# A change to a kernel

A Trainium2 kernel in Tile for eight cores. Each change is traced through the code before it is run; then its result is given, and at the end why.

## The inputs

From the reference program:

~~~python
kernel_name = 'mk_conv_seq_d1_conv_nchw512_a78a9c'
_drawn_inputs = setup_float32
def setup_float32(seed: int = 0):
    np.random.seed(seed)
    _w = jnp.asarray
    def _rec_inputs():
        import jax
        import jax.numpy as jnp
        _gk = jax.random.key(0)
        x = -0.000125 + 0.9999 * jax.random.normal(jax.random.fold_in(_gk, 1), (4, 512, 128, 128), jnp.float32)
        return x
    x = _rec_inputs()
    def _L0_conv_setup():
        import jax, jax.numpy as jnp
        import numpy as np
        B, C, H, W = (4, 512, 128, 128)
        CQ = C // 8
        key = jax.random.key(0)
        ks = jax.random.split(key, 8)
        s = 0.05
        return {'x': jax.random.normal(ks[0], (B, C, H, W), jnp.float32), 'Wq': jax.random.normal(ks[1], (CQ, C), jnp.float32) * s, 'bq': jax.random.normal(ks[2], (CQ,), jnp.float32) * s, 'Wk': jax.random.normal(ks[3], (CQ, C), jnp.float32) * s, 'bk': jax.random.normal(ks[4], (CQ,), jnp.float32) * s, 'Wv': jax.random.normal(ks[5], (C, C), jnp.float32) * s, 'bv': jax.random.normal(ks[6], (C,), jnp.float32) * s, 'gamma': jax.random.uniform(ks[7], (1,), jnp.float32)}
    _L0_conv_all = _L0_conv_setup()
    _L0_conv_in = {k: v for k, v in _L0_conv_all.items() if k in ('Wq', 'bq', 'Wk', 'bk', 'Wv', 'bv', 'gamma', )}
    del _L0_conv_all
    return {
        "x": x,
        "L0_conv_Wq": _L0_conv_in["Wq"],
        "L0_conv_bq": _L0_conv_in["bq"],
        "L0_conv_Wk": _L0_conv_in["Wk"],
        "L0_conv_bk": _L0_conv_in["bk"],
        "L0_conv_Wv": _L0_conv_in["Wv"],
        "L0_conv_bv": _L0_conv_in["bv"],
        "L0_conv_gamma": _L0_conv_in["gamma"],
    }
def setup_float32(seed=0):
    import zlib
    import numpy as np
    out = dict(_drawn_inputs(seed))
    spreads = {}
    factors = {}
    for name, (base, spread) in spreads.items():
        noise = np.random.default_rng([zlib.crc32(name.encode()), seed]).standard_normal(out[name].shape)
        drawn = base * np.exp(spread * noise) if base else spread * noise
        out[name] = jnp.asarray(drawn.astype(out[name].dtype))
    for name, factor in factors.items():
        out[name] = (out[name] * factor).astype(out[name].dtype)
    return out
def setup_inputs():
    return {k: jnp.asarray(v).astype(jnp.bfloat16) for k, v in setup_float32(0).items()}
~~~

## The kernel

This version passes the check below.

~~~python
from concourse import bass, mybir
from concourse.libnrt import logical_to_physical_core_id, get_dma_mask_from_physical, PhysicalAddress
from concourse.masks import make_identity
BF = mybir.dt.bfloat16
F32 = mybir.dt.float32
ACTF = mybir.ActivationFunctionType
ALU = mybir.AluOpType
AX = mybir.AxisListType
GROUPS = [list(range(8))]
P = 128
def input_shard_spec():
    return {"x": (None, None, ("core_a", "core_b", "hbm"), None)}
def kernel(tc, ins, outs):
    nc = tc.nc
    x, out = ins["x"], outs[0]
    pid = nc.sync.partition_id()
    behind = []
    def in_turn(cc):
        if behind:
            tc.add_manual_dep(cc.barrier_signals[0], behind[-1].name, mybir.DependencyInfo(
                mybir.DependencyClass.NoSync, mybir.DependencyReason.DATA), reason="collectives in turn")
    def turn_over():
        behind.append(next(i for i in reversed(nc.cur_bb.bb.instructions) if i.engine == mybir.EngineType.Pool))
    def gather(land, z, stream):
        with tc.collective(replica_groups=GROUPS, shared_outs=[land], shared_ins=[z], sems=2,
                           stream=stream, alternate_barrier_sems=True) as cc:
            in_turn(cc)
            arrived, sent = cc.sems
            for arm in tc.SwitchCoreId([mybir.EngineType.Pool], n=256):
                r = arm.logical % 8
                me = arm.pa.phys
                to = logical_to_physical_core_id(arm.logical - r, arm.node_id_4) % 128
                if r == 0:
                    cc.wait_entry_barrier(synchronizes=[])
                    cc.wait_inc(arrived, 7 * 8, acquire=[land])
                else:
                    pa = PhysicalAddress.from_phys(to)
                    cc.remote_dma(land[:, r - 1], z, remote_sem=arrived, local_sem=sent, pid=pa.pnc, routing_id=pa.rid,
                                  dma_engine_mask=route(me, to))
                    cc.wait_inc(sent, 8, acquire=[], acquire_for_writing=[z])
        turn_over()
    def after(d, e, why):
        tc.add_manual_dep(d.ins, e.ins.name, mybir.DependencyInfo(
            mybir.DependencyClass.Sync, mybir.DependencyReason.DATA), reason=why)
    def route(a, b):
        m = get_dma_mask_from_physical(a, b)
        while m.bit_count() > 8:
            m &= m - 1
        return m
    def alltoall(stream, *moves):
        k = len(moves)
        dsts, srcs = [m[0] for m in moves], [m[1] for m in moves]
        swap = [len(d.shape) == 3 and d.shape[1] == 16 for d in dsts]
        pushed = nc.gpsimd.remote_dma_broadcast_local_sem_inc
        made = {}
        with tc.collective(replica_groups=GROUPS, shared_outs=dsts, shared_ins=srcs, sems=k + 3, stream=stream,
                           alternate_barrier_sems=True) as cc:
            in_turn(cc)
            landed, (done, sent, extra) = cc.sems[:k], cc.sems[k:k + 3]
            def transfers(m, to, mask, pnc, at):
                key = (m, to, mask, pnc, at.phys)
                if key in made:
                    return made[key]
                d, s, _ = moves[m]
                engines = [e for e in range(16) if mask >> e & 1]
                def piece(a, b):
                    dst = bass.Dst(b, rid=at.rid, pnc=at.pnc, write_sem=landed[m].sem)
                    return [bass.Src(a, pnc=pnc, read_sem=done.sem)], [dst]
                if swap[m]:
                    calls = []
                    for half in range(2):
                        lists = [[] for _ in engines]
                        for i in range(16):
                            p = 16 * to + i
                            lists[i % len(engines)] += [piece(s[p:p + 1, j], d[j:j + 1, i]) for j in range(8 * half, 8 * half + 8)]
                        calls.append([bass.RemoteDMATransfer(dma_engine_mask=1 << e, pieces=l) for e, l in zip(engines, lists)])
                else:
                    calls = [[bass.RemoteDMATransfer(dma_engine_mask=mask, pieces=[
                        piece(s[:, 256 * to:256 * to + 256], d[:, 0:256])])]]
                made[key] = calls
                return calls
            n = [8 * (2 if w else 1) for w in swap]
            for arm in tc.SwitchCoreId([mybir.EngineType.Pool], n=256):
                r = arm.logical % 8
                me = arm.pa.phys
                def phys(s):
                    return logical_to_physical_core_id(arm.logical - r + s, arm.node_id_4) % 128
                if r == 0:
                    cc.wait_entry_barrier(synchronizes=[])
                    for m, d in enumerate(dsts):
                        cc.wait_inc(landed[m], 14 + n[m], acquire=[d])
                    cc.wait_inc(done, 8 * sum(n), acquire=[], acquire_for_writing=srcs)
                else:
                    pa = PhysicalAddress.from_phys(phys(0))
                    mask = route(me, phys(0))
                    for m, (d, s, pat) in enumerate(moves):
                        cc.remote_dma_broadcast_einops(d, s, remote_sem=landed[m], rearrange=pat, local_sem=sent)
                    for m in range(k):
                        for call in transfers(m, r, mask, pa.pnc, arm.pa):
                            cc.remote_dma_fused(call, local_sem=sent)
                        if r == 1:
                            for call in transfers(m, 0, mask, pa.pnc, pa):
                                cc.remote_dma_fused(call, local_sem=extra)
                    for m, d in enumerate(dsts):
                        cc.wait_inc(landed[m], 14 + n[m], acquire=[d])
                    cc.wait_inc(sent, k * pushed + sum(n), acquire=[], acquire_for_writing=srcs)
                    if r == 1:
                        cc.wait_inc(extra, sum(n), acquire=[], acquire_for_writing=srcs)
        turn_over()
    with (
        tc.sbuf_pool(name="const", bufs=1) as cp,
        tc.sbuf_pool(name="xp", bufs=3) as xp,
        tc.sbuf_pool(name="vp", bufs=2) as vp,
        tc.sbuf_pool(name="dbl", bufs=1) as dp,
        tc.sbuf_pool(name="single", bufs=1) as sp,
        tc.sbuf_pool(name="small", bufs=2) as mp,
        tc.sbuf_pool(name="work", bufs=2) as wp,
        tc.sbuf_pool(name="land", bufs=3) as lp,
        tc.psum_pool(name="big", bufs=4) as pb,
        tc.psum_pool(name="pe", bufs=2) as pe,
        tc.psum_pool(name="pt", bufs=2) as pt,
    ):
        xt, vt, vot, oht, pr, pctt = {}, {}, {}, {}, {}, {}
        qks = sp.tile([P, 8, 16, 16], BF, name="qks")
        qkt = sp.tile([P, 2, 8, 16, 16], BF, name="qkt")
        qkc, qrow = qkt[0:64], qkt[64:128, 0].rearrange("p s w h -> p (s w h)")
        z0 = cp.tile([P, 2, 1024], BF, name="z0")
        ident = cp.tile([P, P], BF, name="ident")
        negid = cp.tile([P, P], BF, name="negid")
        wqkT = cp.tile([P, 4, P], BF, name="wqkT")
        wvT = cp.tile([P, 4, 512], BF, name="wvT")
        bqk = cp.tile([P, 1], F32, name="bqk")
        gam = cp.tile([P, 1], F32, name="gam")
        gbv = cp.tile([P, 4], F32, name="gbv")
        bqkb = cp.tile([P, 1], BF, name="bqkb")
        gamb = cp.tile([P, 1], BF, name="gamb")
        bvb = cp.tile([P, 4], BF, name="bvb")
        evacs = {}
        def load_x(b, behind=()):
            t = xp.tile([P, 2, 4, 1024], BF, name="xs")
            for G in range(2):
                for k in range(0, 4, 2):
                    d = nc.sync.dma_start(out=t[:, G, k:k + 2], in_=x[b, k * P:(k + 2) * P, 8 * G:8 * G + 8].rearrange("(k p) h w -> p k (h w)", p=P))
                    if behind:
                        after(d, behind[min(len(behind) - 1, 2 * G + k // 2)], "leave the engines to the exchanges")
            xt[b] = t
        units = [(0, 0, 128), (0, 128, 128), (0, 256, 256)] + [(b, 256 * f, 256) for b in range(1, 4) for f in range(2)]
        stores = []
        with tc.collective(replica_groups=GROUPS, sems=96, stream="ring", alternate_barrier_sems=True) as cc:
            cc.wait_entry_barrier(synchronizes=[])
        sa = vp.tile([P, 2, 16 * P], BF, name="vrow")
        sb = vp.tile([P, 2, 16 * P], BF, name="vrow")
        wqk = sb[:, 0, 0:512]
        wv = sa[:, 0].rearrange("p (m c) -> p m c", m=4)
        nc.scalar.dma_start(out=wqk[0:64], in_=ins["L0_conv_Wq"][:, :])
        nc.scalar.dma_start(out=wqk[64:128], in_=ins["L0_conv_Wk"][:, :])
        load_x(0)
        nc.scalar.dma_start(out=wv, in_=ins["L0_conv_Wv"].rearrange("(m p) c -> p m c", p=P))
        with nc.allow_non_contiguous_dma(reason="small"):
            nc.scalar.dma_start(out=bqkb[0:64], in_=ins["L0_conv_bq"].rearrange("(p o) -> p o", o=1))
            nc.scalar.dma_start(out=bqkb[64:128], in_=ins["L0_conv_bk"].rearrange("(p o) -> p o", o=1))
            nc.scalar.dma_start(out=bvb[:], in_=ins["L0_conv_bv"].rearrange("(m p) -> p m", p=P))
            nc.scalar.dma_start(out=gamb[:], in_=ins["L0_conv_gamma"].rearrange("(p o) -> p o", o=1).broadcast_to([P, 1]))
        make_identity(nc, ident[:])
        nc.vector.tensor_scalar_mul(negid[:], ident[:], -1e30)
        nc.vector.tensor_copy(bqk[:], bqkb[:])
        nc.vector.tensor_copy(gam[:], gamb[:])
        nc.vector.tensor_scalar(gbv[:], bvb[:], gam[:], None, op0=ALU.mult)
        tq = pt.tile([P, 4, P], BF, name="tps")
        for k in range(4):
            nc.tensor.transpose(tq[:, k], wqk[:, k * P:(k + 1) * P], ident[:])
        nc.vector.tensor_copy(wqkT[:], tq[:])
        def prep_wv():
            for k in range(4):
                tv = pt.tile([P, 4, P], BF, name="tps")
                for m in range(4):
                    nc.tensor.transpose(tv[:, m], wv[:, m, k * P:(k + 1) * P], ident[:])
                nc.vector.tensor_copy(wvT[:, k].rearrange("p (m c) -> p m c", m=4), tv[:])
        halves = {}
        def unit_tile(pool, name, u):
            if u == 1:
                t = halves[name]
            else:
                t = halves[name] = pool.tile([P, 2, 16 * P], BF, name=name)
            if u < 2:
                return t[:, u].rearrange("p (h c) -> p h c", h=16)
            return t[:].rearrange("p a f -> p (a f)").rearrange("p (h c) -> p h c", h=16)
        def qk_proj(b):
            xs = xt[b]
            for g in range(4):
                ps = pb.tile([P, 512], F32, name="big")
                for k in range(4):
                    nc.tensor.matmul(ps[:], wqkT[:, k], xs[:, g // 2, k, (g % 2) * 512:(g % 2) * 512 + 512], start=(k == 0), stop=(k == 3))
                nc.scalar.activation(qrow[:, g * 512:(g + 1) * 512], ps[0:64], ACTF.Identity, bias=bqk[0:64])
                nc.scalar.activation(
                    qks[:, :, :, g * 4:(g + 1) * 4].rearrange("p s w h -> p h s w"),
                    ps[:].rearrange("p (h s w) -> p h s w", h=4, s=8), ACTF.Identity, bias=bqk[:])
                if b == 0 and g == 1:
                    prep_wv()
            pr[b] = {}
        def v_proj(u, G):
            b, c0, W = units[u]
            xs, n = xt[b], 512 // W
            if G == 0:
                vt[u] = unit_tile(vp, "vrow", u)
            for hg in range(8 * G // n, 8 * (G + 1) // n):
                ps = pb.tile([P, n, W], F32, name="big")
                for i in range(n):
                    h = n * hg + i
                    for k in range(4):
                        nc.tensor.matmul(ps[:, i], xs[:, h // 8, k, (h % 8) * P:(h % 8 + 1) * P], wvT[:, k, c0:c0 + W],
                                         start=(k == 0), stop=(k == 3))
                if hg % 2 == 0:
                    d = nc.scalar.activation(vt[u][:, n * hg:n * hg + n], ps[:], ACTF.Copy, scale=gam[:])
                else:
                    d = nc.vector.tensor_scalar(vt[u][:, n * hg:n * hg + n], ps[:], gam[:], None, op0=ALU.mult)
                evacs.setdefault(u, []).append(d)
        def mv_qk():
            return [(qkc[:, t].rearrange("p r w h -> p (r w h)"), qks[64 * t:64 * t + 64].rearrange("p r w h -> p (r w h)"),
                     "R p (S e) -> S p (R e)") for t in range(2)]
        def mv_v(u):
            vot[u] = unit_tile(dp, "vo", u)
            return (vot[u], vt[u], "R (S w) h c -> S (R h) w c")
        def mv_o(u):
            oht[u] = unit_tile(dp, "ohr", u)
            return (oht[u], vot[u], "R (S h) w c -> S (R w) h c")
        def mv_st(b):
            sr = mp.tile([P, 16, 4], BF, name="sr")
            pr[b]['sr'] = sr
            return (sr[:], pr[b]['sc'][:], "R (S h) w c -> S (R w) h c")
        def col_weights(b):
            pct = sp.tile([P, 16, P], BF, name="pct")
            sc = mp.tile([P, 16, 4], BF, name="sc")
            lh = mp.tile([P, 16], F32, name="lh")
            nc.vector.memset(sc[:, :, 3:4], 0.0)
            for g in range(4):
                qcg = wp.tile([P, 4, 8, 16], BF, name="qcg")[0:64]
                nc.vector.tensor_copy(qcg, qkc[:, 0, :, 4 * g:4 * g + 4, :].rearrange("p r w h -> p w r h"))
                e = pe.tile([P, 4, P], F32, name="e")
                nc.tensor.matmul(e[:], negid[:], ident[:].unsqueeze(1).broadcast_to([P, 4, P]), start=True, stop=False)
                for i in range(4):
                    w = 4 * g + i
                    nc.tensor.matmul(e[:, i], qcg[:, i].rearrange("p r h -> p (r h)"), qkc[:, 1, :, w, :], start=False, stop=(i == 3))
                nc.vector.tensor_reduce(sc[:, 4 * g:4 * g + 4, 0], e[:], axis=AX.X, op=ALU.max, negate=True)
                pc = wp.tile([P, 4, P], BF, name="pc")
                for i in range(4):
                    w = 4 * g + i
                    nc.scalar.activation(pc[:, i], e[:, i], ACTF.Exp, bias=sc[:, w, 0:1], accum_out=lh[:, w:w + 1])
                tp = pt.tile([P, 4, P], BF, name="tps")
                for i in range(4):
                    nc.tensor.transpose(tp[:, i], pc[:, i], ident[:])
                nc.scalar.copy(pct[:, 4 * g:4 * g + 4], tp[:])
            nc.vector.tensor_copy(sc[:, :, 1], lh[:])
            nc.vector.tensor_tensor(sc[:, :, 2], lh[:], sc[:, :, 1], op=ALU.subtract)
            pr[b]['sc'] = sc
            pctt[b] = pct
        def row_weights(b):
            prow = sp.tile([P, 16, P], BF, name="prow")
            nmw = mp.tile([P, 16], F32, name="nmw")
            lw = mp.tile([P, 16], F32, name="lw")
            for g in range(4):
                e = pe.tile([P, 4, P], F32, name="e")
                for i in range(4):
                    h = 4 * g + i
                    kr = qks[64:128, :, :, h].rearrange("p s w -> p (s w)")
                    nc.tensor.matmul(e[:, i], qrow[:, h * P:(h + 1) * P], kr, start=True, stop=True)
                nc.vector.tensor_reduce(nmw[:, 4 * g:4 * g + 4], e[:], axis=AX.X, op=ALU.max, negate=True)
                for i in range(4):
                    h = 4 * g + i
                    nc.scalar.activation(prow[:, h], e[:, i], ACTF.Exp, bias=nmw[:, h:h + 1], accum_out=lw[:, h:h + 1])
            pr[b].update(prow=prow, nmw=nmw, lw=lw)
        def column(u):
            b, c0, W = units[u]
            pct, vo, n = pctt[b], vot[u], 512 // W
            for wg in range(16 // n):
                ps = pb.tile([P, n, W], F32, name="big")
                for i in range(n):
                    w = n * wg + i
                    nc.tensor.matmul(ps[:, i], pct[:, w], vo[:, w], start=True, stop=True)
                if wg % 4 != 3:
                    nc.scalar.copy(vo[:, n * wg:n * wg + n], ps[:])
                else:
                    nc.vector.tensor_copy(vo[:, n * wg:n * wg + n], ps[:])
        def combine(b):
            sr, prow, nmw, lw = (pr[b][k] for k in ('sr', 'prow', 'nmw', 'lw'))
            lhr = mp.tile([P, 16], F32, name="lhr")
            nm = mp.tile([P, 16], F32, name="nm")
            ab = mp.tile([P, 2, 16], F32, name="ab")
            den = mp.tile([P, 2, 16], F32, name="den")
            rl = mp.tile([P, 16], F32, name="rl")
            nmr = sr[:, :, 0]
            nc.vector.tensor_tensor(lhr[:], sr[:, :, 1], sr[:, :, 2], op=ALU.add)
            nc.vector.tensor_tensor(nm[:], nmr, nmw[:], op=ALU.min)
            nc.vector.tensor_tensor(ab[:, 0], nm[:], nmr, op=ALU.subtract)
            nc.vector.tensor_tensor(ab[:, 1], nm[:], nmw[:], op=ALU.subtract)
            nc.scalar.activation(ab[:], ab[:], ACTF.Exp)
            nc.vector.tensor_tensor(den[:, 0], ab[:, 0], lhr[:], op=ALU.mult)
            nc.vector.tensor_tensor(den[:, 1], ab[:, 1], lw[:], op=ALU.mult)
            nc.vector.tensor_tensor(rl[:], den[:, 0], den[:, 1], op=ALU.add)
            nc.vector.reciprocal(rl[:], rl[:])
            nc.vector.tensor_tensor(ab[:], ab[:], rl[:].unsqueeze(1).broadcast_to([P, 2, 16]), op=ALU.mult)
            dg = sp.tile([P, 16, P], BF, name="dg")
            pr[b].update(ab=ab, dg=dg)
        def mix(b, g):
            prow, ab, dg = (pr[b][k] for k in ('prow', 'ab', 'dg'))
            tp = pt.tile([P, 4, P], BF, name="tps")
            for i in range(4):
                h = 4 * g + i
                nc.vector.tensor_scalar(prow[:, h], prow[:, h], ab[:, 1, h:h + 1], None, op0=ALU.mult)
                nc.vector.tensor_scalar(dg[:, h], ident[:], ab[:, 0, h:h + 1], None, op0=ALU.mult)
                nc.tensor.transpose(tp[:, i], prow[:, h], ident[:])
            nc.scalar.copy(prow[:, 4 * g:4 * g + 4], tp[:])
        def final(u, G):
            b, c0, W = units[u]
            ohr, xs, vrow = oht[u], xt[b], vt[u]
            dg, pwt = pr[b]['dg'], pr[b]['prow']
            for g in (2 * G, 2 * G + 1):
                if c0 == 0:
                    mix(b, g)
            for g in (2 * G, 2 * G + 1):
                for m in range(W // P):
                    ps = pb.tile([P, 512], F32, name="big")
                    for i in range(4):
                        h = 4 * g + i
                        nc.tensor.matmul(ps[:, i * P:(i + 1) * P], vrow[:, h, m * P:(m + 1) * P], pwt[:, h], start=True, stop=False)
                        nc.tensor.matmul(ps[:, i * P:(i + 1) * P], ohr[:, h, m * P:(m + 1) * P], dg[:, h], start=False, stop=True)
                    k = c0 // P + m
                    xv = xs[:, G, k, (g % 2) * 512:(g % 2) * 512 + 512]
                    zv = z0[:, G, (g % 2) * 512:(g % 2) * 512 + 512] if u == 0 else xv
                    nc.vector.scalar_tensor_tensor(zv, ps[:], gbv[:, k:k + 1], xv, op0=ALU.add, op1=ALU.add)
        def emit(u, G):
            b, c0, W = units[u]
            nk = W // P
            zs = z0[:, G:G + 1] if u == 0 else xt[b][:, G, c0 // P:c0 // P + nk]
            land = lp.tile([P, 7, 2048], BF, name="land")[:, :, 0:nk * 1024].rearrange("p r (k f) -> p r k f", k=nk)
            gather(land, zs, f"z{len(stores) // 8 % 3}")
            ov = out[b, c0:c0 + W].rearrange("(k p) h w -> p k (h w)", p=P)
            for r in range(8):
                o = r * 2048 + G * 1024
                d = nc.sync.dma_start(out=ov[:, :, o:o + 1024], in_=zs if r == 0 else land[:, r - 1], cond=(pid == 0), cond_hint=True)
                deep = 3 if nk == 2 else 5
                if len(stores) >= deep:
                    after(d, stores[-deep], "few stores in flight")
                stores.append(d)
        def V(u):
            v_proj(u, 0)
            v_proj(u, 1)
        def F(u):
            final(u, 0)
            final(u, 1)
        qk_proj(0)
        alltoall('q', *mv_qk())
        V(0)
        alltoall('v', mv_v(0))
        v_proj(1, 0)
        col_weights(0)
        column(0)
        alltoall('o', mv_o(0), mv_st(0))
        row_weights(0)
        v_proj(1, 1)
        load_x(1, evacs[1])
        alltoall('v', mv_v(1))
        v_proj(2, 0)
        load_x(2, evacs[2])
        combine(0)
        final(0, 0)
        emit(0, 0)
        final(0, 1)
        emit(0, 1)
        column(1)
        alltoall('o', mv_o(1))
        v_proj(2, 1)
        alltoall('v', mv_v(2))
        F(1)
        emit(1, 0)
        qk_proj(1)
        alltoall('q', *mv_qk())
        emit(1, 1)
        column(2)
        alltoall('o', mv_o(2))
        V(3)
        alltoall('v', mv_v(3))
        col_weights(1)
        F(2)
        emit(2, 0)
        emit(2, 1)
        for b in range(1, 4):
            u = 2 * b + 1
            column(u)
            alltoall('o', mv_o(u), mv_st(b))
            if b > 1:
                emit(u - 1, 1)
            row_weights(b)
            V(u + 1)
            if b == 1:
                load_x(3, evacs[4])
            alltoall('v', mv_v(u + 1))
            if b < 3:
                qk_proj(b + 1)
                alltoall('q', *mv_qk())
            combine(b)
            F(u)
            emit(u, 0)
            column(u + 1)
            alltoall('o', mv_o(u + 1))
            emit(u, 1)
            if b < 3:
                V(u + 2)
                alltoall('v', mv_v(u + 2))
                col_weights(b + 1)
            F(u + 1)
            emit(u + 1, 0)
        emit(8, 1)
~~~

## The check

Each version is built for the chip and then run in the instruction-level simulator with its race detector on. The run must end, and the outputs must be finite and agree with the reference within bounds. A version can fail by a data race, a semaphore race, a deadlock, NaN or inf, wrong values, a read of memory that it has not written, or a refusal by the build. The simulator fills memory that was never written with NaN and refuses most reads of bytes that still belong to an earlier tile. Tile gives a tile its slot at its first write; tiles of one tag take their slots in the order in which the code first writes them, while other ready work may be reordered; a deadlock over slots is found when the kernel is built. The race detector takes semaphore waits and drains, with what follows from them, as order. Queue order serves between TensorE's matmuls and transposes, except in the row-tile case below; on another engine it does not order a compute instruction's write after an earlier compute instruction's read, whatever the distance. It also counts as data races, when nothing orders them, two engines on one PSUM bank and 32-partition quadrant, reads included; two matmuls from different row tiles of one tiling mode into one bank and quadrant; and two Pool instructions in which different Q7 cores both read or both write the same 16 partitions, the cores being counted from each operand's start partition. A wait on an engine's compute instruction covers its earlier compute instructions. Most reads of SBUF or PSUM bytes last written under another tensor's name are refused, padding included.

## Change 1, to the kernel above

~~~diff
--- before.py
+++ after.py
@@ -21,23 +21,30 @@
                 mybir.DependencyClass.NoSync, mybir.DependencyReason.DATA), reason="collectives in turn")
     def turn_over():
         behind.append(next(i for i in reversed(nc.cur_bb.bb.instructions) if i.engine == mybir.EngineType.Pool))
+    def halves_of(land, z):
+        if z.shape[1] == 2:
+            return [(land[:, :, i:i + 1], z[:, i:i + 1]) for i in range(2)]
+        return [(land[:, :, :, 512 * i:512 * i + 512], z[:, :, 512 * i:512 * i + 512]) for i in range(2)]
     def gather(land, z, stream):
-        with tc.collective(replica_groups=GROUPS, shared_outs=[land], shared_ins=[z], sems=2,
+        with tc.collective(replica_groups=GROUPS, shared_outs=[land], shared_ins=[z], sems=3,
                            stream=stream, alternate_barrier_sems=True) as cc:
             in_turn(cc)
-            arrived, sent = cc.sems
+            *arrived, sent = cc.sems
+            parts = halves_of(land, z)
             for arm in tc.SwitchCoreId([mybir.EngineType.Pool], n=256):
                 r = arm.logical % 8
                 me = arm.pa.phys
                 to = logical_to_physical_core_id(arm.logical - r, arm.node_id_4) % 128
                 if r == 0:
                     cc.wait_entry_barrier(synchronizes=[])
-                    cc.wait_inc(arrived, 7 * 8, acquire=[land])
+                    for a, (l, _) in zip(arrived, parts):
+                        cc.wait_inc(a, 7 * 8, acquire=[l])
                 else:
                     pa = PhysicalAddress.from_phys(to)
-                    cc.remote_dma(land[:, r - 1], z, remote_sem=arrived, local_sem=sent, pid=pa.pnc, routing_id=pa.rid,
-                                  dma_engine_mask=route(me, to))
-                    cc.wait_inc(sent, 8, acquire=[], acquire_for_writing=[z])
+                    for a, (l, part) in zip(arrived, parts):
+                        cc.remote_dma(l[:, r - 1], part, remote_sem=a, local_sem=sent, pid=pa.pnc, routing_id=pa.rid,
+                                      dma_engine_mask=route(me, to))
+                    cc.wait_inc(sent, 16, acquire=[], acquire_for_writing=[z])
         turn_over()
     def after(d, e, why):
         tc.add_manual_dep(d.ins, e.ins.name, mybir.DependencyInfo(
@@ -119,6 +126,7 @@
         tc.psum_pool(name="big", bufs=4) as pb,
         tc.psum_pool(name="pe", bufs=2) as pe,
         tc.psum_pool(name="pt", bufs=2) as pt,
+        tc.psum_pool(name="ps1", bufs=1) as ps1,
     ):
         xt, vt, vot, oht, pr, pctt = {}, {}, {}, {}, {}, {}
         qks = sp.tile([P, 8, 16, 16], BF, name="qks")
@@ -126,6 +134,8 @@
         qkc, qrow = qkt[0:64], qkt[64:128, 0].rearrange("p s w h -> p (s w h)")
         z0 = cp.tile([P, 2, 1024], BF, name="z0")
         ident = cp.tile([P, P], BF, name="ident")
+        ones = cp.tile([P, 1], BF, name="ones")
+        blank = cp.tile([P, 512], BF, name="blank")
         negid = cp.tile([P, P], BF, name="negid")
         wqkT = cp.tile([P, 4, P], BF, name="wqkT")
         wvT = cp.tile([P, 4, 512], BF, name="wvT")
@@ -145,7 +155,7 @@
                         after(d, behind[min(len(behind) - 1, 2 * G + k // 2)], "leave the engines to the exchanges")
             xt[b] = t
         units = [(0, 0, 128), (0, 128, 128), (0, 256, 256)] + [(b, 256 * f, 256) for b in range(1, 4) for f in range(2)]
-        stores = []
+        stores, emitted = [], []
         with tc.collective(replica_groups=GROUPS, sems=96, stream="ring", alternate_barrier_sems=True) as cc:
             cc.wait_entry_barrier(synchronizes=[])
         sa = vp.tile([P, 2, 16 * P], BF, name="vrow")
@@ -155,27 +165,32 @@
         nc.scalar.dma_start(out=wqk[0:64], in_=ins["L0_conv_Wq"][:, :])
         nc.scalar.dma_start(out=wqk[64:128], in_=ins["L0_conv_Wk"][:, :])
         load_x(0)
-        nc.scalar.dma_start(out=wv, in_=ins["L0_conv_Wv"].rearrange("(m p) c -> p m c", p=P))
         with nc.allow_non_contiguous_dma(reason="small"):
             nc.scalar.dma_start(out=bqkb[0:64], in_=ins["L0_conv_bq"].rearrange("(p o) -> p o", o=1))
             nc.scalar.dma_start(out=bqkb[64:128], in_=ins["L0_conv_bk"].rearrange("(p o) -> p o", o=1))
+            nc.scalar.dma_start(out=wv, in_=ins["L0_conv_Wv"].rearrange("(m p) c -> p m c", p=P))
+            nc.scalar.dma_start(out=gamb[:], in_=ins["L0_conv_gamma"].rearrange("(p o) -> p o", o=1).broadcast_to([P, 1]))
             nc.scalar.dma_start(out=bvb[:], in_=ins["L0_conv_bv"].rearrange("(m p) -> p m", p=P))
-            nc.scalar.dma_start(out=gamb[:], in_=ins["L0_conv_gamma"].rearrange("(p o) -> p o", o=1).broadcast_to([P, 1]))
         make_identity(nc, ident[:])
         nc.vector.tensor_scalar_mul(negid[:], ident[:], -1e30)
-        nc.vector.tensor_copy(bqk[:], bqkb[:])
-        nc.vector.tensor_copy(gam[:], gamb[:])
-        nc.vector.tensor_scalar(gbv[:], bvb[:], gam[:], None, op0=ALU.mult)
+        nc.vector.memset(ones[:], 1.0)
+        nc.vector.memset(blank[:], 0.0)
+        for i in range(3):
+            warm = pb.tile([P, 512], F32, name="big")
+            for j in range(5):
+                nc.tensor.matmul(warm[:], blank[:, 0:P], blank[:], start=True, stop=True)
         tq = pt.tile([P, 4, P], BF, name="tps")
         for k in range(4):
             nc.tensor.transpose(tq[:, k], wqk[:, k * P:(k + 1) * P], ident[:])
         nc.vector.tensor_copy(wqkT[:], tq[:])
+        nc.vector.tensor_copy(bqk[:], bqkb[:])
         def prep_wv():
             for k in range(4):
                 tv = pt.tile([P, 4, P], BF, name="tps")
                 for m in range(4):
                     nc.tensor.transpose(tv[:, m], wv[:, m, k * P:(k + 1) * P], ident[:])
                 nc.vector.tensor_copy(wvT[:, k].rearrange("p (m c) -> p m c", m=4), tv[:])
+            nc.vector.tensor_copy(gam[:], gamb[:])
         halves = {}
         def unit_tile(pool, name, u):
             if u == 1:
@@ -191,14 +206,17 @@
                 ps = pb.tile([P, 512], F32, name="big")
                 for k in range(4):
                     nc.tensor.matmul(ps[:], wqkT[:, k], xs[:, g // 2, k, (g % 2) * 512:(g % 2) * 512 + 512], start=(k == 0), stop=(k == 3))
-                nc.scalar.activation(qrow[:, g * 512:(g + 1) * 512], ps[0:64], ACTF.Identity, bias=bqk[0:64])
+                if b == 0:
+                    nc.vector.tensor_scalar(qrow[:, g * 512:(g + 1) * 512], ps[0:64], bqk[0:64], None, op0=ALU.add)
+                else:
+                    nc.scalar.activation(qrow[:, g * 512:(g + 1) * 512], ps[0:64], ACTF.Identity, bias=bqk[0:64])
                 nc.scalar.activation(
                     qks[:, :, :, g * 4:(g + 1) * 4].rearrange("p s w h -> p h s w"),
                     ps[:].rearrange("p (h s w) -> p h s w", h=4, s=8), ACTF.Identity, bias=bqk[:])
-                if b == 0 and g == 1:
-                    prep_wv()
+            if b == 0:
+                prep_wv()
             pr[b] = {}
-        def v_proj(u, G):
+        def v_proj(u, G, act=None):
             b, c0, W = units[u]
             xs, n = xt[b], 512 // W
             if G == 0:
@@ -210,7 +228,7 @@
                     for k in range(4):
                         nc.tensor.matmul(ps[:, i], xs[:, h // 8, k, (h % 8) * P:(h % 8 + 1) * P], wvT[:, k, c0:c0 + W],
                                          start=(k == 0), stop=(k == 3))
-                if hg % 2 == 0:
+                if act if act is not None else hg % 2 == 0:
                     d = nc.scalar.activation(vt[u][:, n * hg:n * hg + n], ps[:], ACTF.Copy, scale=gam[:])
                 else:
                     d = nc.vector.tensor_scalar(vt[u][:, n * hg:n * hg + n], ps[:], gam[:], None, op0=ALU.mult)
@@ -231,7 +249,7 @@
         def col_weights(b):
             pct = sp.tile([P, 16, P], BF, name="pct")
             sc = mp.tile([P, 16, 4], BF, name="sc")
-            lh = mp.tile([P, 16], F32, name="lh")
+            lh = ps1.tile([P, 16], F32, name="lh")
             nc.vector.memset(sc[:, :, 3:4], 0.0)
             for g in range(4):
                 qcg = wp.tile([P, 4, 8, 16], BF, name="qcg")[0:64]
@@ -245,11 +263,14 @@
                 pc = wp.tile([P, 4, P], BF, name="pc")
                 for i in range(4):
                     w = 4 * g + i
-                    nc.scalar.activation(pc[:, i], e[:, i], ACTF.Exp, bias=sc[:, w, 0:1], accum_out=lh[:, w:w + 1])
+                    nc.scalar.activation(pc[:, i], e[:, i], ACTF.Exp, bias=sc[:, w, 0:1])
                 tp = pt.tile([P, 4, P], BF, name="tps")
                 for i in range(4):
                     nc.tensor.transpose(tp[:, i], pc[:, i], ident[:])
                 nc.scalar.copy(pct[:, 4 * g:4 * g + 4], tp[:])
+                for i in range(4):
+                    w = 4 * g + i
+                    nc.tensor.matmul(lh[:, w:w + 1], pct[:, w], ones[:], start=True, stop=True)
             nc.vector.tensor_copy(sc[:, :, 1], lh[:])
             nc.vector.tensor_tensor(sc[:, :, 2], lh[:], sc[:, :, 1], op=ALU.subtract)
             pr[b]['sc'] = sc
@@ -307,7 +328,10 @@
             for i in range(4):
                 h = 4 * g + i
                 nc.vector.tensor_scalar(prow[:, h], prow[:, h], ab[:, 1, h:h + 1], None, op0=ALU.mult)
-                nc.vector.tensor_scalar(dg[:, h], ident[:], ab[:, 0, h:h + 1], None, op0=ALU.mult)
+                if b == 0:
+                    nc.scalar.activation(dg[:, h], ident[:], ACTF.Copy, scale=ab[:, 0, h:h + 1])
+                else:
+                    nc.vector.tensor_scalar(dg[:, h], ident[:], ab[:, 0, h:h + 1], None, op0=ALU.mult)
                 nc.tensor.transpose(tp[:, i], prow[:, h], ident[:])
             nc.scalar.copy(prow[:, 4 * g:4 * g + 4], tp[:])
         def final(u, G):
@@ -333,15 +357,22 @@
             nk = W // P
             zs = z0[:, G:G + 1] if u == 0 else xt[b][:, G, c0 // P:c0 // P + nk]
             land = lp.tile([P, 7, 2048], BF, name="land")[:, :, 0:nk * 1024].rearrange("p r (k f) -> p r k f", k=nk)
-            gather(land, zs, f"z{len(stores) // 8 % 3}")
+            gather(land, zs, f"z{len(emitted) % 3}")
             ov = out[b, c0:c0 + W].rearrange("(k p) h w -> p k (h w)", p=P)
-            for r in range(8):
-                o = r * 2048 + G * 1024
-                d = nc.sync.dma_start(out=ov[:, :, o:o + 1024], in_=zs if r == 0 else land[:, r - 1], cond=(pid == 0), cond_hint=True)
-                deep = 3 if nk == 2 else 5
-                if len(stores) >= deep:
-                    after(d, stores[-deep], "few stores in flight")
-                stores.append(d)
+            for i in range(2):
+                for r in range(8):
+                    o = r * 2048 + G * 1024
+                    zr = zs if r == 0 else land[:, r - 1]
+                    if nk == 2:
+                        to, zr = ov[:, i:i + 1, o:o + 1024], zr[:, i:i + 1]
+                    else:
+                        to, zr = ov[:, :, o + 512 * i:o + 512 * i + 512], zr[:, :, 512 * i:512 * i + 512]
+                    d = nc.sync.dma_start(out=to, in_=zr, cond=(pid == 0), cond_hint=True)
+                    deep = 5 if nk == 2 else 8
+                    if len(stores) >= deep:
+                        after(d, stores[-deep], "few stores in flight")
+                    stores.append(d)
+            emitted.append(u)
         def V(u):
             v_proj(u, 0)
             v_proj(u, 1)
@@ -350,17 +381,19 @@
             final(u, 1)
         qk_proj(0)
         alltoall('q', *mv_qk())
-        V(0)
+        v_proj(0, 0, act=False)
+        v_proj(0, 1, act=False)
         alltoall('v', mv_v(0))
-        v_proj(1, 0)
+        row_weights(0)
+        nc.vector.tensor_scalar(gbv[:], bvb[:], gam[:], None, op0=ALU.mult)
+        v_proj(1, 0, act=False)
         col_weights(0)
         column(0)
         alltoall('o', mv_o(0), mv_st(0))
-        row_weights(0)
         v_proj(1, 1)
         load_x(1, evacs[1])
         alltoall('v', mv_v(1))
-        v_proj(2, 0)
+        v_proj(2, 0, act=True)
         load_x(2, evacs[2])
         combine(0)
         final(0, 0)
@@ -373,16 +406,17 @@
         alltoall('v', mv_v(2))
         F(1)
         emit(1, 0)
+        emit(1, 1)
         qk_proj(1)
         alltoall('q', *mv_qk())
-        emit(1, 1)
         column(2)
         alltoall('o', mv_o(2))
-        V(3)
+        v_proj(3, 0)
+        F(2)
+        emit(2, 0)
+        v_proj(3, 1)
         alltoall('v', mv_v(3))
         col_weights(1)
-        F(2)
-        emit(2, 0)
         emit(2, 1)
         for b in range(1, 4):
             u = 2 * b + 1
~~~

### Trace

1. The hunks in order.
- `halves_of` and `gather`: three semaphores instead of two, two transfers per sender, `wait_inc(sent, 16)`.
- New pool `tc.psum_pool(name="ps1", bufs=1)`.
- New const tiles `ones` [P,1] BF and `blank` [P,512] BF; a new list `emitted`.
- Order of the small loads; `gam` is now copied in `prep_wv`, and `gbv` is written after `row_weights(0)`.
- Three `warm` tiles of tag "big", five matmuls each.
- `qk_proj`: VectorE writes `qrow` for b = 0; `prep_wv` runs after the four groups.
- `v_proj`: an `act` argument picks the engine.
- `col_weights`: `lh` moves to PSUM (tag "lh" in `ps1`), filled by matmuls against `ones`.
- `mix`: ScalarE writes `dg` for b = 0.
- `emit`: sixteen half stores, `deep` 5 or 8.
- Schedule: `row_weights(0)`, `emit(1, 1)`, `F(2)`, `emit(2, 0)` and the V(3) halves move.

2. Gather. Do the halves and counts fit? For u = 0, `zs = z0[:, G:G + 1]` is [P,1,1024], so `z.shape[1]` is 1. The parts are then `land[:, :, :, 0:512]` with `z[:, :, 0:512]`, and the same for 512:1024. For nk = 2, `z.shape[1] == 2` gives `land[:, :, i:i + 1]`, and `l[:, r - 1]` is [P,1,1024], matching `part`. `route` cuts the mask to at most 8 engines. The old constants were 8 per sender at `sent` and 7 * 8 at `arrived`. Now each of two `arrived` semaphores takes 7 × 8 = 56, and `sent` takes 8 + 8 = 16. The wait for 16 is the full total of both transfers, so no partial value is trusted. Unpacking `*arrived, sent = cc.sems` from three gives two and one. The counts agree.

3. PSUM space. How many banks do the open pools claim? All four are entered in the same `with` and stay open to the end.
- "big": `pb.tile([P, 512], F32)` is 512 × 4 = 2048 bytes, one bank; `[P, n, W]` has n·W = 512, also one bank. bufs = 4 makes 4 banks.
- "e": `pe.tile([P, 4, P], F32)` is 4 × 128 × 4 = 2048 bytes. bufs = 2 makes 2 banks.
- "tps": `pt.tile([P, 4, P], BF)` is 4 × 128 × 2 = 1024 bytes, padded to a bank. bufs = 2 makes 2 banks.
The earlier code stands at 4 + 2 + 2 = 8 banks. The Trainium skill's PSUM page gives 8 banks of 2 KiB per partition, so PSUM was exactly full.
- "lh": `ps1.tile([P, 16], F32)` is 64 bytes, padded to a bank. bufs = 1 makes 1 bank.
The sum becomes 9 banks, 18432 bytes against 16384.

4. Can the ninth bank be avoided? Raw bytes would be 8192 + 4096 + 2048 + 64 = 14400, which fits only if small tiles shared banks. PSUM tiles are padded to a bank, and two live tiles never share one, so the two "tps" slots cannot fold into one, nor can "lh" sit beside them. No pool's `bufs` was lowered in the diff: the context lines still print `bufs=4`, `bufs=2`, `bufs=2`. No pool closes before `col_weights`. The old `lh` lived in `mp`, in SBUF, so moving it frees nothing in PSUM. The space is not there, on any schedule.

5. Is the new use of `lh` otherwise legal? `nc.tensor.matmul(lh[:, w:w + 1], pct[:, w], ones[:], start=True, stop=True)` contracts over the partitions of the transposed weights, giving the row sum of each query. Each column is one complete group, so clearing bits over the bank harms no open sum. `nc.vector.tensor_copy(sc[:, :, 1], lh[:])` reads PSUM, and the following subtract has one PSUM input and one SBUF input, within the one-PSUM-input rule. The sum is now taken over bf16-rounded weights, which is the precision the numerator uses. No separate fault.

6. SBUF, in bytes, since `blank` adds 1024. xs 49152, vrow 16384, vo and ohr 16384, qks 4096, qkt 8192, pct, prow and dg 12288, qcg and pc 4096, land 3 × 28672 = 86016. That is 196608. The const tiles z0, ident, negid, wqkT and wvT add 9728, making 206336. `blank` gives 207360, and `ones` with the six small vectors 7 × 32 = 224 at 32-byte padding. The `mp` tags: sr, sc, ab, den at 2 × 128 each are 1024; nmw, lw, lhr, nm, rl at 2 × 64 each are 640. Total 209248, under about 208 KiB. SBUF fits.

7. First writes. `ones` and `blank` are set by `memset` before the warm matmuls and `col_weights`. `warm` is written and never read, and the slot comes back after its matmuls. `gam` is copied at the end of `prep_wv`, which `qk_proj(0)` calls before `v_proj(0, 0, act=False)`. `gbv` is written before `final(0, 0)`. `bqk` is copied before `qk_proj(0)`. Each reader comes after its writer in the code.

8. Operands on changed engines. `nc.vector.tensor_scalar(qrow[...], ps[0:64], bqk[0:64], ...)` reads PSUM and writes SBUF partitions 64:128, with a [64,1] scalar. ScalarE's `scale=ab[:, 0, h:h + 1]` is a [P,1] F32 pointer. Both are allowed forms.

9. Moved calls. `row_weights(0)` reads `qrow` and `qks`, both written in `qk_proj(0)`; the 'q' exchange writes only `qkt[0:64]`. `F(2)` between the halves of V(3) reads `oht[2]`, filled by `alltoall('o', mv_o(2))` just above. vt[3] takes the vrow slot of units 0 and 1, whose readers end in `F(1)`. In `emit`, stores of one half read `land[:, r - 1]` slices inside the acquired ranges, and `after` points backwards with 5 or 8 in flight. No cycle shows.

10. Weighing. Semaphores, shapes, SBUF and order all hold in the printed lines. The one fault is the ninth PSUM bank demanded by `ps1` when `big`, `pe` and `pt` already take all eight. It does not depend on timing and would be met while the kernel is being built, before any run. The forecast is a refusal for lack of PSUM space; the remaining doubt is only whether the allocator could pack the 1 KiB and 64-byte tiles, which bank padding speaks against.

Verdict before the run: the build refuses it (chance of passing: 5 in 100).

### Result

The version was refused by the build.

~~~text
ValueError: Not enough space for pool "ps1" with 2 kb per partition, max_allocated=0 in MemoryType.PSUM. There was 0 banks left
Pool allocated at kernel.py:156
~~~

## Trying a fix

Step 3 of the trace found this fault: pool "ps1" asks for one 2 kb bank while "big", "pe" and "pt" hold all eight, hence "0 banks left". The repair must place `lh` in an existing bank; tag "big" already rotates four F32 banks.

~~~diff
--- before.py
+++ after.py
@@ -127,5 +127,4 @@
         tc.psum_pool(name="pe", bufs=2) as pe,
         tc.psum_pool(name="pt", bufs=2) as pt,
-        tc.psum_pool(name="ps1", bufs=1) as ps1,
     ):
         xt, vt, vot, oht, pr, pctt = {}, {}, {}, {}, {}, {}
@@ -250,5 +249,5 @@
             pct = sp.tile([P, 16, P], BF, name="pct")
             sc = mp.tile([P, 16, 4], BF, name="sc")
-            lh = ps1.tile([P, 16], F32, name="lh")
+            lh = pb.tile([P, 512], F32, name="big")[:, 0:16]
             nc.vector.memset(sc[:, :, 3:4], 0.0)
             for g in range(4):
~~~

Without `ps1` the pools claim 4 + 2 + 2 = 8 banks. `lh` holds one "big" slot until the subtract; `col_weights` writes no other tile of that tag, and everything it needs comes from earlier code, so no slot cycle should arise. Three slots remain for `column`. The remaining risk is a fault that the refused build hid, in the halved gathers, the moved calls or the denser stores; the traced counts and SBUF total favour a pass. Chance of passing: 80 in 100.

The patched version passed the check.

The patched version passed the check; it was not run on a chip. The patch cures the fault: eight banks are claimed, and the sums over `ones` stay in PSUM. It gives up one of the four "big" slots from `lh`'s first write to the subtract in `col_weights`. A spare part of a "tps" bank, filled and read group by group, might be another place. Nor did the repair have to use an existing bank, as the text before the patch says: lowering the `bufs` of one PSUM pool by one would also free a bank. Lowering a pool's `bufs` was not run. The gather, store and schedule hunks passed only together; none was tested alone.

## Why change 1 failed

The Trainium skill's PSUM page gives eight banks of 2 KiB per partition. Every slot of a PSUM pool takes whole banks, and pools open together add up. Before the change these lines were safe because `lh` lived in SBUF, in `mp`, and `big`, `pe` and `pt` used PSUM exactly. Moving `lh` out of `mp` freed nothing there.

On a chip. The build refuses this version, so no program exists and nothing reaches a chip.

The trace in hindsight. The forecast of a refusal was right. Steps 3 and 4 decided it, and both hold. The result settles the doubt left in step 10: the allocator does not pack the 1 KiB and 64-byte tiles into shared banks. The build stopped before anything in steps 2 and 5 to 9 was run. The patched version keeps those lines, apart from where `lh` is placed, and its pass agrees with their findings as a whole without testing any hunk alone.

To carry over. When a change adds a PSUM pool or tag, add up bufs times whole 2 KiB banks over every tag of every pool open at that point, counting even a 64-byte tile as one bank, and compare with eight.
